# Adaptive-layernorm state-space layer with chunked scan and feed-forward block

A Trainium2 kernel in raw Bass, and a series of changes to it. Each change is traced through the code, then its result is given.

The kernel writes one instruction stream per engine inside a `Block`, and explicit semaphores order the streams. In each of two halves of 32 channel groups, `pe` doubles matrix powers through `PV` and `WP`, forms the convolution taps, and scans the chunk states, while `act` and `dve` evacuate PSUM and, with `gp`, build operands. `sp` stores the taps to `kscr` and reads them back as Toeplitz blocks into the three slots of `Tring`. For each group a state matmul opens `PS` bank `g % 4`, the `Tring` matmuls accumulate onto it, and `dve` moves the sum into `XY`. The last part runs units of two row tiles through normalisation, GELU, the output product and the feed-forward block, and `sp` stores them.

## The inputs

The reference program's inputs, by name, type and shape:

~~~text
L0_attn_x: float32 [1, 8192, 512]
L0_attn_A: float32 [512, 16, 16]
L0_attn_Bm: float32 [512, 16]
L0_attn_Cm: float32 [512, 16]
L0_attn_Dm: float32 [512]
L0_attn_ln_w: float32 [512]
L0_attn_ln_b: float32 [512]
L0_attn_W_out: float32 [512, 512]
L0_attn_b_out: float32 [512]
L0_ffn_Win: float32 [512, 64]
L0_ffn_bin_: float32 [64]
L0_ffn_W1: float32 [64, 16]
L0_ffn_b1: float32 [64, 16]
L0_ffn_W2: float32 [64, 16]
L0_ffn_b2: float32 [64]
L0_ffn_Wout: float32 [64, 512]
L0_ffn_bout: float32 [512]
L0_c: float32 [1, 512]
L0_wmod: float32 [512, 3072]
~~~

## The kernel

This version passes the check below. Parts that the changes do not touch are left out, as marked.

~~~python
import numpy as np
import concourse.bass as bass
from concourse import mybir
from contextlib import ExitStack
P = 128
D = 512
T = 8192
NS = 16
L = P
NC = T // L
GC = P // NS
NG = D // GC
HALVES = 2
HG = NG // HALVES
HD = D // HALVES
OCT = HG // 8
LEVELS = 7
PW = L
H0 = L - NC
SCANS = 6
STEPS = LEVELS * OCT
SSTEPS = SCANS * OCT
HSTEPS = STEPS + SSTEPS
QB = D // P
M = 64
INNER = 16
EPS = 1e-5
TPS = 4
NT = NC // TPS
TPU = 2
NU = NC // TPU
UW = TPU * P
XS = 8
FP = 2
LAG = 4
RELU_RING = 4
XR = 14
XC = 6
CB = 8
NB = NC // CB
MOD_STEP = 8
LNB = 4
LNA = 8
BDR = 4
BW = 4 * NS
QD = range(0, P, BW)
def adaln_ssm_kernel(nc, x_in, A_in, Bm_in, Cm_in, Dm_in, lnw_in, lnb_in, Wo_in, bo_in,
                     Win_in, bin_in, W1_in, b1_in, W2_in, b2_in, Wout_in, bout_in, c_in, wmod_in, out):
    f32 = mybir.dt.float32
    bf16 = mybir.dt.bfloat16
    ALU = mybir.AluOpType
    ACT = mybir.ActivationFunctionType
    AX = mybir.AxisListType
    kscr = nc.dram_tensor("kernel_taps", [D, 2 * L], f32, kind="Internal").ap()
    x_t = x_in[0].rearrange("(c p) d -> p c d", p=P)
    out_t = out[0].rearrange("(c p) d -> p c d", p=P)
    ctx = ExitStack()
    with ctx:
        def sb(name, shape, dt=f32):
            return ctx.enter_context(nc.sbuf_tensor(name, shape, dt))
        def sem(name):
            return ctx.enter_context(nc.semaphore(name))
        XY = sb("XY", [P, NB, D // 2, CB, 2])
        def column(c):
            return XY[:, c // CB, :, c % CB, :]
        def rows_of(ap):
            return ap.rearrange("p (i a) -> p i a", a=2)
        def pair_of(i):
            return XY[:, :, i, :, :].rearrange("p b c a -> p b (c a)")
        def channel(d):
            return XY[:, :, d // 2, :, d % 2]
        def flat_block(b):
            return XY[:, b, :, :, :].rearrange("p i c a -> p (i c a)")
        A0 = sb("arenaA", [P, 8736])
        PV = A0[:, 0:HG * 144].rearrange("p (g w) -> p g w", w=144)
        WP = A0[:, 4608:4608 + HG * 129].rearrange("p (g w) -> p g w", w=129)
# ... lines 77 to 79 left out
        UR = C0[:, 4096:5120]
        ROWS = sb("ROWS", [P, 4, D])
# ... lines 82 to 86 left out
        ST = sb("ST", [P, 3, NC])
        ccol = sb("ccol", [P, QB])
        DmT = sb("DmT", [P, QB])
        cbsb = sb("cbsb", [P, 2 * QB])
        lnwb = sb("lnwb", [P, 2 * QB])
        bs6 = sb("bs6", [P, 4, 6])
        half_neg = sb("half_neg", [P, 8])
        CA1, SA, GA, GB = (ROWS[:, i, :] for i in range(4))
        mean_x, rstd_x, nmr_x = (ST[:, i, :] for i in range(3))
        wm = [flat_block(4 + i // 2)[:, (i % 2) * 2048:(i % 2 + 1) * 2048].rearrange("p (k n) -> p k n", k=QB) for i in range(6)]
        crep = GB.rearrange("p (k m) -> p k m", k=4)
        bcn = bcs[:, 0:128]
        CST = bcs[:, 0:128]
        BCT = bcs[:, 128:256]
        CM = UR.rearrange("p (g c) -> p g c", c=4 * GC)
        Uring = C0[:, 5120:6144].rearrange("p (r w) -> p r w", r=2)
        ktz = C0[:, 6144:6656].rearrange("p (b w) -> p b w", b=2)
        BDH = UR.rearrange("p (r h c) -> p r h c", r=2, h=GC)
        Tring = C0[:, 5120:8192].rearrange("p (r h i) -> p r h i", r=3, h=GC)
        xst = [C0[:, 5120 + r * D:5120 + (r + 1) * D] for r in range(XC)]
        xst += [flat_block(NB - 1)[:, r * D:(r + 1) * D] for r in range(XR - XC)]
        def slot(c):
            return c % XR if c < NC - 2 else c - (NC - 2)
        def turn(c):
            return 16 * (c // XR + 1) if c < NC - 2 else 16 * ((NC - 3) // XR + 2)
        ktu = C0[:, 6656:6912].rearrange("p (b w) -> p b w", b=2)
        ktsa = C0[:, 6912:7168].rearrange("p (b w) -> p b w", b=2)
        kts = C0[:, 7168:7424]
        zT = A0[:, 0:2048].rearrange("p (r q t) -> p r q t", r=2, q=QB)
        x2T = A0[:, 2048:3072].rearrange("p (q t) -> p q t", q=QB)
        hatX = A0[:, 3072:4096].rearrange("p (t d) -> p t d", t=TPU)
        rr = A0[:, 4096:5120].rearrange("p (r t) -> p r t", r=RELU_RING)
        gS = GA.rearrange("p (r t) -> p r t", r=2)
        hatY = C0[:, 0:1024].rearrange("p (t d) -> p t d", t=TPU)
# ... lines 121 to 136 left out
        SB = b1f[:, 128:192]
# ... lines 138 to 149 left out
        PS = ctx.enter_context(nc.psum_tensor("PS", [P, 8, 512], f32))
        def pv_ps(r):
            return PS[:, 2 * r:2 * r + 2, :].rearrange("p b (s w) -> p (b s) w", w=128)
        def w_ps(r):
            return PS[:, 4 + r, :].rearrange("p (g w) -> p g w", w=64)
        S = {}
# ... lines 156 to 170 left out
        MOD_ORDER = [1, 0, 4, 3, 2, 5]
        H_A, H_B = range(INNER // 2), range(INNER // 2, INNER)
        def tiles_of(n):
            return range(NC * n // STEPS, NC * (n + 1) // STEPS)
        block = ctx.enter_context(nc.Block())
        @block.sync
        def _(sp):
            with nc.allow_non_contiguous_dma(reason="columns of a few hundred elements"):
                sp.dma_start(ccol[:, :], c_in[0].rearrange("(k p) -> p k", p=P)).then_inc(S["ld_c"], 16)
                sp.dma_start(bcn[0:64, :], Bm_in.rearrange("(g c) n -> g (c n)", c=GC)).then_inc(S["ld_bc"], 16)
                sp.dma_start(bcn[64:128, :], Cm_in.rearrange("(g c) n -> g (c n)", c=GC)).then_inc(S["ld_bc"], 16)
                wv = wmod_in.rearrange("(k p) n -> p k n", p=P)
            Av = A_in.rearrange("(g c) n m -> (c n) g m", c=GC)
            def load_A(half):
                sp.dma_start(PV[:, :, PW:PW + NS], Av[:, half * HG:(half + 1) * HG, :]).then_inc(S["ld_A"], 16)
            load_A(0)
            with nc.allow_non_contiguous_dma(reason="columns of a few hundred elements"):
# ... lines 188 to 190 left out
            def load_x(c):
                if c >= XR:
                    sp.wait_ge(S["xh_r"], (c - XR if c < NC - 2 else NC - 8 + slot(c)) + 1)
                sp.dma_start(xst[slot(c)], x_t[:, c, :]).then_inc(x_ld[slot(c)], 16)
            for c in range(NC):
# ... lines 196 to 200 left out
            def load_last_weights(g):
                with nc.allow_non_contiguous_dma(reason="columns of a few hundred elements"):
                    if g == 1:
                        sp.wait_ge(S["lvl_mm"], HALVES * HSTEPS)
                        sp.dma_start(WoN, Wo_in.rearrange("(o p) d -> p o d", p=P)).then_inc(S["ld_wo"], 16)
                    if g == 4:
                        sp.dma_start(WinS[:, :, :], Win_in.rearrange("(q p) m -> p q m", p=P)).then_inc(S["ld_w"], 16)
                    if g in (5, 6):
                        rows = slice(64 * (g - 5), 64 * (g - 4))
                        for dst, src in ((W1c, W1_in), (b1c, b1_in), (W2c, W2_in)):
                            sp.dma_start(dst[rows, :], src).then_inc(S["ld_w"], 16)
                    if g in (7, 8):
                        rows = slice(64 * (g - 7), 64 * (g - 6))
                        sp.dma_start(b2c[rows, :], b2_in.rearrange("(m a) -> m a", a=1)).then_inc(S["ld_w"], 16)
                        sp.dma_start(binc[rows, :], bin_in.rearrange("(m a) -> m a", a=1)).then_inc(S["ld_w"], 16)
                    if g == 11:
                        sp.wait_ge(S["wo_tr"], QB)
                        sp.dma_start(b1row, bo_in.partition_broadcast(P)).then_inc(S["ld_w"], 16)
                        sp.dma_start(b2row, bout_in.partition_broadcast(P)).then_inc(S["ld_w"], 16)
                    if g in (12, 13):
                        sp.dma_start(WoutN[64 * (g - 12):64 * (g - 11), :], Wout_in).then_inc(S["ld_w"], 16)
            for half in range(HALVES):
                if half:
                    sp.wait_ge(S["o_mm"], half * HG)
                    sp.wait_ge(S["bdh_r"], half * HG)
                    load_A(half)
                sp.wait_ge(S["kt_r"], 2 * (half + 1))
                sp.dma_start(kscr[half * HD:(half + 1) * HD, :].rearrange("(b p) w -> p b w", p=P), ktz).then_inc(S["k_saved"], 16)
                sp.wait_ge(S["k_saved"], 16 * (half + 1))
                sp.wait_ge(S["u_mm"], 8 * (half + 1))
                sp.wait_ge(S["yb_mm"], half + 1)
                for g in range(HG):
                    n = half * HG + g
                    if n >= 3:
                        sp.wait_ge(S["t_mm"], n - 2)
                    row = (half * HG + g) * GC
                    src = bass.AP(kscr.tensor, row * 2 * L, [[1, P], [2 * L, GC], [1, L]])
                    sp.dma_start(Tring[:, n % 3, :, :], src).then_inc(t_ld[n % 3], 16)
                    if half == HALVES - 1:
                        load_last_weights(g)
            sp.wait_ge(S["t_mm"], NG)
            sp.wait_ge(S["bdh_r"], NG)
            def load_unit(u):
                sp.dma_start(xr[u % XS], x_t[:, u * TPU:(u + 1) * TPU, :]).then_inc(xc_ld[u % XS], 16)
            for u in range(XS):
                if u == 0:
                    sp.wait_ge(S["prep_r"], 2)
                load_unit(u)
            for u in range(NU):
                b = u % XS
                sp.wait_ge(S["x3_r"], TPU * (u + 1))
                sp.dma_start(out_t[:, u * TPU:(u + 1) * TPU, :], xr[b]).then_inc(x_st[b], 16)
                if u + XS < NU:
# ... lines 254 to 258 left out
        def _(gp):
            nch = [0]
            def chain(ins):
                nch[0] += 1
                ins.then_inc(S["pchain"], 1)
                gp.wait_ge(S["pchain"], nch[0])
# ... lines 265 to 272 left out
            gp.affine_select(out=mask8[:, :], in_=mask8[:, :], compare_op=ALU.is_ge, fill=0.0, base=NS - 1,
                             pattern=[[NS, GC]], channel_multiplier=-1).then_inc(S["consts"], 1)
            gp.wait_ge(S["consts"], 3)
            def rstd_of(var, mean, rstd, nmr, w, done):
                chain(gp.tensor_scalar(rstd, var, EPS, 0.0, ALU.add, ALU.add))
                chain(gp.tensor_tensor(rstd, rstd, half_neg[:, 0:w], ALU.pow))
                chain(gp.tensor_tensor(nmr, mean, rstd, ALU.mult))
                gp.tensor_scalar(nmr, nmr, -1.0, 0.0, ALU.mult, ALU.add).then_inc(done, 1)
            def power_blocks(half, n):
                step = half * HSTEPS + n
# ... lines 283 to 291 left out
                gp.tensor_tensor(BDs[:, step % BDR, :, :].rearrange("p g (a m) -> p g a m", m=NS), src, msk,
                                 ALU.mult).then_inc(S["bdp_r"], 1)
            gp.wait_ge(S["par_r"], 6)
            for half in range(HALVES):
                base = half * HSTEPS
                for n in range(STEPS):
                    power_blocks(half, n)
                    if half == 0:
                        for c in tiles_of(n):
                            c1 = 0 if c == 0 else c + 2
                            if c1 % LNB == 0 and c1 < NC:
                                gp.wait_ge(S["bn_r"], c1 + LNB)
                                cc = slice(c1, c1 + LNB)
                                rstd_of(rstd_x[:, cc], mean_x[:, cc], rstd_x[:, cc], nmr_x[:, cc], LNB, S["rst_r"])
                    if half == 0 and n == STEPS - 4:
                        gp.wait_ge(S["cst_mm"], 1)
                        chain(gp.memset(suffix, 1.0))
                        gp.affine_select(out=suffix, in_=suffix, compare_op=ALU.is_ge, fill=0.0, base=0,
                                         pattern=[[-1, P]], channel_multiplier=1).then_inc(S["suf_r"], 1)
                    if n == STEPS - 2:
                        if half == 0:
                            gp.wait_ge(S["bct_ev"], 1)
                        else:
                            gp.wait_ge(S["o_mm"], half * HG)
                        chain(gp.memset(CM, 0.0))
                        for m in range(4):
                            cb = BCT[:, 64 + half * HG + m:64 + (half + 1) * HG:4].unsqueeze(2).to_broadcast([P, HG // 4, GC])
                            gp.tensor_tensor(CM[:, m::4, GC * m:GC * m + GC], cb,
                                             mask8[:, :].unsqueeze(1).to_broadcast([P, HG // 4, GC]), ALU.mult).then_inc(S["cm_r"], 1)
                if half == 0:
                    gp.wait_ge(S["xh_r"], NC)
                else:
                    gp.wait_ge(S["t_mm"], half * HG)
                gp.memset(ktz, 0.0).then_inc(S["kz_r"], 1)
                for i in range(OCT):
                    power_blocks(half, STEPS + i)
                gp.wait_ge(S["k_mm"], half + 1)
                gp.memset(BDH[:, :, :, 0:1], 0.0).then_inc(S["bz_r"], 1)
                for i in range(OCT, SSTEPS):
                    power_blocks(half, STEPS + i)
                for g in range(HG):
                    n = half * HG + g
                    if g % 8 == 0:
                        gp.wait_ge(S["scan_h"], half * SSTEPS + SSTEPS - OCT + g // 8 + 1)
                    if g >= 2:
                        gp.wait_ge(S["o_mm"], n - 1)
                    gp.tensor_tensor(BDH[:, g % 2, :, 1:NC], PV[:, g, H0:H0 + NC - 1].unsqueeze(1).to_broadcast([P, GC, NC - 1]),
                                     mask8[:, :].unsqueeze(2).to_broadcast([P, GC, NC - 1]), ALU.mult).then_inc(S["bdh_r"], 1)
            def rstd_y(v):
                gp.wait_ge(S["yst"], v + 1)
                if v >= 2:
                    gp.wait_ge(S["yh_r"], TPS * (v - 1))
                rstd_of(mvy[:, :, 1], mvy[:, :, 0], sy[:, v % 2, 0, :], sy[:, v % 2, 1, :], TPS, S["yr_r"])
            def residual(u):
                gp.wait_ge(xc_ld[u % XS], 16 * (u // XS + 1))
                for t in range(TPU):
                    c = TPU * u + t
                    chain(gp.tensor_scalar(tmp, xr[u % XS][:, t, :], rstd_x[:, c:c + 1], nmr_x[:, c:c + 1], ALU.mult, ALU.add))
                    chain(gp.tensor_tensor(tmp, tmp, Grow, ALU.mult))
                    gp.tensor_tensor(xr[u % XS][:, t, :], xr[u % XS][:, t, :], tmp, ALU.add).then_inc(S["xres_r"], 1)
                    gp.wait_ge(S["xres_r"], c + 1)
            gp.wait_ge(S["prep_r"], 2)
            rstd_y(0)
# ... lines 355 to 368 left out
        def _(act):
            act.wait_ge(S["ld_c"], 16)
            act.activation(ccol[:, :], ccol[:, :], ACT.Silu).then_inc(S["silu_r"], 1)
            act.wait_ge(S["bct_mm"], 1)
            act.activation(BCT, PS[:, 7, 0:128], ACT.Copy).then_inc(S["bct_ev"], 1)
            act.wait_ge(S["bct_ev"], 1)
            def normalise_x(c):
                act.wait_ge(S["rst_r"], c // LNB + 1)
                if c % CB == 0 and 4 <= c // CB < 7:
                    act.wait_ge(S["mod_mm"], 2 * (c // CB - 3))
                if c == NC - CB:
                    act.wait_ge(S["xh_r"], NC - CB)
                act.activation(column(c), rows_of(xst[slot(c)]), ACT.Identity, scale=rstd_x[:, c:c + 1],
                               bias=nmr_x[:, c:c + 1]).then_inc(S["xh_r"], 1)
            for half in range(HALVES):
                base = half * HSTEPS
                if half:
                    act.wait_ge(S["o_mm"], half * HG)
                    act.wait_ge(S["bdh_r"], half * HG)
                act.activation(PV[:, :, PW - 1], BCT[:, half * HG:(half + 1) * HG], ACT.Copy).then_inc(S["v0_r"], 1)
                act.activation(WP[:, :, L], BCT[:, 64 + half * HG:64 + (half + 1) * HG], ACT.Copy).then_inc(S["v0_r"], 1)
                for c in tiles_of(0) if half == 0 else ():
                    normalise_x(c)
                for n in range(STEPS):
                    if half == 0 and n + 1 < STEPS:
                        for c in tiles_of(n + 1):
                            normalise_x(c)
                    k, o, r, w = n // OCT, n % OCT, (base + n) % 2, 2 ** (n // OCT)
                    if half == 0 and n == STEPS - 4:
                        act.wait_ge(S["cst_mm"], 1)
                        act.activation(CST, PS[:, 6, 0:128], ACT.Copy).then_inc(S["cst_ev"], 1)
                    act.wait_ge(S["lvl_mm"], base + n + 1)
                    act.activation(PV[:, 8 * o:8 * o + 8, PW:PW + NS], pv_ps(r)[:, :, w:w + NS], ACT.Copy)
                    act.activation(PV[:, 8 * o:8 * o + 8, PW - 2 * w:PW - w], pv_ps(r)[:, :, 0:w], ACT.Copy)
                    act.activation(WP[:, 8 * o:8 * o + 8, L + 1 - 2 * w:L + 1 - w], w_ps(r)[:, :, 0:w], ACT.Copy).then_inc(S["lvl_ev"], 1)
                act.wait_ge(S["w128_mm"], half + 1)
                act.activation(WP[:, :, 0], PS[:, 5, 0:HG], ACT.Copy).then_inc(S["w128_ev"], 1)
                for q in range(8):
                    n = 8 * half + q
# ... lines 408 to 413 left out
                    if q == 5:
                        act.wait_ge(S["ktt_mm"], half + 1)
                        act.activation(kts, PS[:, 4, HD:2 * HD], ACT.Copy).then_inc(S["ktt_ev"], 1)
                act.wait_ge(S["yb_mm"], half + 1)
                act.wait_ge(S["sv_r"], half + 1)
                act.activation(PV[:, :, 0:GC], PS[:, 5, HD:2 * HD].rearrange("p (g h) -> p g h", h=GC), ACT.Copy).then_inc(S["yb_ev"], 1)
                for i in range(SSTEPS):
                    k, o, n = i // OCT, i % OCT, base + STEPS + i
                    r = n % 2
                    act.wait_ge(S["lvl_mm"], n + 1)
                    act.activation(PV[:, 8 * o:8 * o + 8, PW:PW + NS], pv_ps(r)[:, :, NC:NC + NS], ACT.Copy).then_inc(S["lvl_ev"], 1)
            def yhat(u):
                v = u * TPU // TPS
                act.wait_ge(S["yr_r"], v + 1)
                if u >= 1:
                    act.wait_ge(S["ty_mm"], 2 * u)
                for t in range(TPU):
                    i = (u * TPU + t) % TPS
                    act.activation(rows_of(hatY[:, t, :]), column(u * TPU + t), ACT.Identity, scale=sy[:, v % 2, 0, i:i + 1],
                                   bias=sy[:, v % 2, 1, i:i + 1]).then_inc(S["yh_r"], 1)
            def gelu(u):
                if u >= 2:
                    act.wait_ge(S["o1_mm"], TPU * (u - 1))
                for q in range(QB):
                    act.wait_ge(S["ty_mm"], 2 * u + q // 2 + 1)
                    act.activation(zT[:, u % 2, q, :].rearrange("p (t i) -> p t i", i=P),
                                   PS[:, q // 2, (q % 2) * UW:(q % 2 + 1) * UW].rearrange("p (t i) -> p t i", i=P)[:, :, ::-1],
                                   ACT.Gelu, scale=lnwb[:, q:q + 1], bias=lnwb[:, QB + q:QB + q + 1]).then_inc(S["gelu_r"], 1)
            def xhat2(u):
                act.wait_ge(S["x2rs"], u + 1)
                if u >= 1:
                    act.wait_ge(S["tx_mm"], 2 * u)
                for t in range(TPU):
                    act.activation(hatX[:, t, :], xr[u % XS][:, t, :], ACT.Identity, scale=s2[:, u % 2, 0, t:t + 1],
                                   bias=s2[:, u % 2, 1, t:t + 1]).then_inc(S["xh2_r"], 1)
            def x2_columns(u, bs):
                if u >= 1:
                    act.wait_ge(S["s_mm"], u)
                for b in bs:
                    act.wait_ge(S["tx_mm"], 2 * u + b + 1)
                    act.activation(x2T[:, 2 * b:2 * b + 2, :].rearrange("p q t -> p (q t)"), PS[:, 4, :],
                                   ACT.Copy).then_inc(S["xT_r"], 1)
            def relus(p, hs):
                act.wait_ge(S["s_mm"], FP * (p + 1))
                for h in hs:
                    n = INNER * p + h
                    if n >= RELU_RING:
                        act.wait_ge(S["ffn_r"], n - RELU_RING + 1)
                    act.activation(rr[:, h % RELU_RING, :], PS[:, 5, 0:FP * P], ACT.Relu, scale=W1c[:, h:h + 1],
                                   bias=b1c[:, h:h + 1]).then_inc(S["relu_r"], 1)
# ... lines 464 to 486 left out
        def _(dve):
            nch = [0]
            def chain(ins):
                nch[0] += 1
                ins.then_inc(S["dchain"], 1)
                dve.wait_ge(S["dchain"], nch[0])
            dve.wait_ge(S["silu_r"], 1)
            dve.tensor_copy(crep, ccol[:, :].unsqueeze(2).to_broadcast([P, QB, P])).then_inc(S["crep_r"], 1)
            dve.wait_ge(S["consts"], 3)
            for e in range(2):
                dve.reduce_sum(par[:, e:e + 1], mask8[:, e::2], AX.X).then_inc(S["par_r"], 1)
            for e in range(4):
                dve.reduce_sum(par4[:, e:e + 1], mask8[:, e::4], AX.X).then_inc(S["par_r"], 1)
            dve.wait_ge(S["par_r"], 6)
            dve.reduce_sum(em[:, 0:GC], ident[:, :].rearrange("p (j c) -> p c j", c=GC), AX.X).then_inc(S["em_r"], 1)
            dve.reduce_sum(em[:, GC:], ident[:, :].rearrange("p (j c) -> p j c", c=GC), AX.X).then_inc(S["em_r"], 1)
            dve.wait_ge(S["em_r"], 2)
            dve.tensor_copy(spread.rearrange("p (c n) -> p c n", n=NS), em[:, 0:GC].unsqueeze(2).to_broadcast([P, GC, NS])).then_inc(S["pick_r"], 1)
            def mod_rows(which):
                for i in which:
# ... lines 507 to 535 left out
            def stats_x(c):
                dve.wait_ge(x_ld[slot(c)], turn(c))
                if c >= 4:
                    dve.wait_ge(S["bn_r"], c - 3)
                chain(dve.bn_stats(bs6[:, c % 4, :], xst[slot(c)]))
                dve.bn_aggr(ST[:, 0:2, c], bs6[:, c % 4, :]).then_inc(S["bn_r"], 1)
            def power_mats(half, n):
                step = half * HSTEPS + n
                if step >= BDR:
                    dve.wait_ge(S["lvl_mm"], step - BDR + 1)
                dve.wait_ge(S["bdp_r"], step + 1)
                dve.transpose(BDTs[:, step % BDR, :, :], BDs[:, step % BDR, :, :]).then_inc(S["bdt_r"], 1)
            def y_out(n, g):
                dve.wait_ge(S["t_mm"], n + 1)
                if g == 0:
                    dve.wait_ge(S["yb_ev"], n // HG + 1)
                i = n * GC // 2
                for a in range(2):
                    dst = XY[:, :, i:i + GC // 2, :, a].rearrange("p b i c -> p i b c")
                    src = PS[:, g % 4, :].rearrange("p (i a b c) -> p a i b c", a=2, b=NB, c=CB)[:, a, :, :, :]
                    row = PV[:, g, a:GC:2].unsqueeze(2).unsqueeze(3).to_broadcast([P, GC // 2, NB, CB])
                    ins = dve.tensor_tensor(dst, src, row, ALU.add)
                ins.then_inc(S["y_ev"], 1)
            def split_row(row, dst, k):
                up = PS[:, 7, :]
                if k < 2:
                    chain(dve.tensor_copy(part, row))
                    chain(dve.tensor_copy(up, part))
                    chain(dve.scalar_tensor_tensor(out=row, in0=up, scalar=em[:, k:k + 1], in1=row, op0=ALU.mult, op1=ALU.add))
                else:
                    chain(dve.tensor_scalar(dst, row, em[:, 2:3], None, ALU.mult))
# ... lines 567 to 596 left out
            for half in range(HALVES):
                base = half * HSTEPS
                for n in range(STEPS):
# ... lines 600 to 603 left out
                    if half == 0:
# ... lines 605 to 609 left out
                        if n == MOD_STEP + 12:
                            dve.tensor_tensor(picked.rearrange("p (s j) -> p s j", j=NS), casa[:, :].unsqueeze(2).to_broadcast([P, 2 * QB, NS]),
                                              em[:, GC:].unsqueeze(1).to_broadcast([P, 2 * QB, NS]), ALU.mult).then_inc(S["pick_r"], 1)
                for i in range(OCT):
                    power_mats(half, STEPS + i)
                if half == 0:
                    dve.wait_ge(S["cst_ev"], 1)
                    for a in range(2):
                        dve.tensor_scalar(parca[:, a, :], CST[:, 0:NG], par[:, a:a + 1], None, ALU.mult).then_inc(S["parca_r"], 1)
                dve.wait_ge(S["lvl_ev"], base + STEPS)
                sums = SB[:, half * HG:(half + 1) * HG]
# ... lines 621 to 630 left out
                for b in range(2):
                    dve.tensor_scalar(ktz[:, b, 0:L], ktu[:, b, :], casa[:, 2 * half + b:2 * half + b + 1], None, ALU.mult).then_inc(S["kt_r"], 1)
                for b in range(2):
                    dve.tensor_scalar(ktsa[:, b, :], ktu[:, b, :], casa[:, QB + 2 * half + b:QB + 2 * half + b + 1], None,
                                      ALU.mult).then_inc(S["ksa_r"], 1)
                dve.wait_ge(S["parca_r"], 2)
                dve.wait_ge(S["sv_r"], half + 1)
# ... lines 638 to 660 left out
                for g in range(HG):
                    if half == HALVES - 1 and 7 <= g < 7 + QB:
                        q = g - 7
                        dve.wait_ge(S["wo_tr"], q + 1)
                        dve.tensor_tensor(WoT[:, q, :], PS[:, 6 + q % 2, :], GA, ALU.mult).then_inc(S["wo_ev"], 1)
                    y_out(half * HG + g, g)
                    if half == HALVES - 1:
# ... lines 668 to 715 left out
            def second_residual(u):
                for t in range(TPU):
                    n = TPU * u + t
                    x3 = xr[u % XS][:, t, :]
                    dve.wait_ge(S["o2_mm"], n + 1)
                    dve.wait_ge(S["xh2_r"], n + 1)
                    dve.tensor_tensor(x3, x3, PS[:, 6 + t, :], ALU.add).then_inc(S["x3_r"], 1)
            dve.wait_ge(S["y_ev"], NG)
            y_stats(0, range(TPS))
            y_stats(1, range(TPS))
# ... lines 726 to 740 left out
        def _(pe):
# ... lines 742 to 746 left out
            def mod_row(i):
                j = MOD_ORDER[i]
                pe.wait_ge(ld_wm[j], 16)
                if i:
                    pe.wait_ge(S["mod_ev"], i)
                for k in range(QB):
                    mm = pe.matmul(PS[:, 6 + i % 2, :], crep[:, k, :], wm[i][:, k, :], start=(k == 0), stop=(k == QB - 1))
                mm.then_inc(S["mod_mm"], 1)
            for half in range(HALVES):
                base = half * HSTEPS
                pe.wait_ge(S["v0_r"], 2 * (half + 1))
                if half:
                    pe.wait_ge(S["y_ev"], half * HG)
                for n in range(STEPS):
                    k, o, r, w = n // OCT, n % OCT, (base + n) % 2, 2 ** (n // OCT)
# ... lines 762 to 764 left out
                    if half == 0 and n == STEPS - 6:
                        pe.wait_ge(S["pick_r"], 2)
                        pe.matmul(PS[:, 6, 0:128], spread, picked, start=True, stop=True).then_inc(S["cst_mm"], 1)
                    pe.wait_ge(S["bdt_r"], base + n + 1)
                    if base + n >= 2:
                        pe.wait_ge(S["lvl_ev"], base + n - 1)
                    for j in range(8):
# ... lines 772 to 775 left out
                        for e in QD:
                            mm = pe.matmul(w_ps(r)[e:e + BW, j, 0:w], BDs[e:e + BW, b, j, :], WP[e:e + BW, g, L + 1 - w:L + 1],
                                           start=True, stop=True)
                    mm.then_inc(S["lvl_mm"], 1)
                pe.wait_ge(S["lvl_ev"], base + STEPS)
                pe.wait_ge(S["cm_r"], 4 * (half + 1))
                for b in range(2):
                    for m in range(4):
                        for e in range(4):
                            g = (4 * b + e) * 4 + m
                            mm = pe.matmul(PS[32 * e:32 * e + 32, 4, b * P:(b + 1) * P], CM[:, g, :], PV[:, g, 0:L],
                                           start=(m == 0), stop=(m == 3))
                mm.then_inc(S["k_mm"], 1)
                pe.wait_ge(S["bdt_r"], base + STEPS + OCT)
                for g in range(HG):
                    for e in QD:
                        mm = pe.matmul(PS[e:e + BW, 5, g:g + 1], BDs[e:e + BW, (base + STEPS + g // 8) % BDR, g % 8, :],
                                       WP[e:e + BW, g, L:L + 1], start=True, stop=True)
                mm.then_inc(S["w128_mm"], 1)
                def input_mats(q):
                    n = 8 * half + q
                    if q >= 2:
                        pe.wait_ge(S["ut_ev"], n - 1)
                    for i in range(4):
                        mm = pe.transpose(PS[:, 6 + q % 2, i * P:(i + 1) * P], PV[:, 4 * q + i, 0:L], ident[:, :])
                    mm.then_inc(S["ut_mm"], 1)
                if half == 0:
                    pe.wait_ge(S["cst_ev"], 1)
                    pe.wait_ge(S["xh_r"], NC)
                input_mats(0)
                for q in range(8):
# ... lines 807 to 812 left out
                    for i in range(4):
                        for e in range(4):
                            d = (half * HG + 4 * q + i) * GC + 2 * e
                            mm = pe.matmul(PS[32 * e:32 * e + 32, q % 4, i * P:(i + 1) * P],
                                           Uring[:, q % 2, i * P + 32 * e:i * P + 32 * e + 32], pair_of(d // 2),
                                           start=True, stop=True)
                    mm.then_inc(S["u_mm"], 1)
                    if q == 4:
                        pe.wait_ge(S["ksa_r"], 2 * (half + 1))
                        for b in range(2):
                            mm = pe.transpose(PS[:, 4, HD + b * P:HD + (b + 1) * P], ktsa[:, b, :], ident[:, :])
                        mm.then_inc(S["ktt_mm"], 1)
                pe.wait_ge(S["ktt_ev"], half + 1)
                pe.wait_ge(S["suf_r"], 1)
                pe.matmul(PS[:, 5, HD:2 * HD], suffix, kts, start=True, stop=True).then_inc(S["yb_mm"], 1)
                pe.wait_ge(S["u_ev"], 8 * half + 6)
                for i in range(SSTEPS):
# ... lines 830 to 835 left out
                    for j in range(8):
                        g = 8 * o + j
                        for e in QD:
                            mm = pe.matmul(pv_ps(n % 2)[e:e + BW, j, 0:NS + NC], BDTs[e:e + BW, n % BDR, j, :],
                                           PV[e:e + BW, g, H0:PW + NS], start=True, stop=True)
                    mm.then_inc(S["lvl_mm"], 1)
                pe.wait_ge(S["scan_h"], (half + 1) * SSTEPS)
                pe.wait_ge(S["w128_ev"], half + 1)
                for g in range(HG):
                    n = half * HG + g
                    if half == HALVES - 1 and 6 <= g < 6 + QB:
                        q = g - 6
                        pe.wait_ge(S["ld_wo"], 16)
                        if q >= 2:
                            pe.wait_ge(S["wo_ev"], q - 1)
                        for o in range(QB):
                            mm = pe.transpose(PS[:, 6 + q % 2, o * P:(o + 1) * P], WoN[:, o, q * P:(q + 1) * P], ident[:, :])
                        mm.then_inc(S["wo_tr"], 1)
                    if half == HALVES - 1 and g == 18:
                        pe.wait_ge(S["ld_w"], 16 * 15)
                        for r in range(2):
                            for q in range(QB):
                                mm = pe.matmul(PS[64 * r:64 * r + 64, 5, 0:1], WinS[:, q, :], cbsb[:, 4 + q:5 + q], start=(q == 0), stop=(q == QB - 1))
                        mm.then_inc(S["prep_mm"], 1)
                    if g >= 4:
                        pe.wait_ge(S["y_ev"], n - 3)
                    pe.wait_ge(S["bdh_r"], n + 1)
                    if g == 0:
                        pe.wait_ge(S["bz_r"], half + 1)
                    pe.matmul(PS[:, g % 4, :], WP[:, g, 0:L], BDH[:, g % 2, :, :], start=True, stop=False,
                              skip_group_check=True).then_inc(S["o_mm"], 1)
                    pe.wait_ge(t_ld[n % 3], 16 * (n // 3 + 1))
                    for h in range(GC):
                        for a in range(0, P, 64):
                            mm = pe.matmul(PS[a:a + 64, g % 4, h * NC:(h + 1) * NC], Tring[:, n % 3, h, a:a + 64], channel(n * GC + h),
                                           start=False, stop=(h == GC - 1), skip_group_check=True)
                    mm.then_inc(S["t_mm"], 1)
            pe.wait_ge(S["wo_ev"], QB)
            pe.wait_ge(S["y_ev"], NG)
            pe.wait_ge(S["prep_r"], 2)
            def t_y(u, b):
                pe.wait_ge(S["yh_r"], TPU * (u + 1))
                if u >= 1:
                    pe.wait_ge(S["gelu_r"], QB * (u - 1) + 2 * (b + 1))
                for q in (2 * b, 2 * b + 1):
                    for t in range(TPU):
                        i = (q % 2) * UW + t * P
                        mm = pe.transpose(PS[:, b, i:i + P], hatY[:, t, q * P:(q + 1) * P], ident[:, :])
                mm.then_inc(S["ty_mm"], 1)
            def out1(u, t, qs):
                n = TPU * u + t
                if qs[0] == 0:
                    pe.wait_ge(S["gelu_r"], QB * (u + 1))
                    if u >= 1:
                        pe.wait_ge(S["x2_r"], n - TPU + 1)
                for q in qs:
                    pe.matmul(PS[:, 2 + t, :], zT[:, u % 2, q, t * P:(t + 1) * P], WoT[:, q, :], start=(q == 0), stop=False)
                if qs[-1] == QB - 1:
                    pe.matmul(PS[:, 2 + t, :], ones_bf[0:3, :], bias1[0:3, :], start=False, stop=True).then_inc(S["o1_mm"], 1)
            def t_x(u, b):
                pe.wait_ge(S["xh2_r"], TPU * (u + 1))
                if 2 * u + b >= 1:
                    pe.wait_ge(S["xT_r"], 2 * u + b)
                for q in (2 * b, 2 * b + 1):
                    for t in range(TPU):
                        i = (q % 2) * UW + t * P
                        mm = pe.transpose(PS[:, 4, i:i + P], hatX[:, t, q * P:(q + 1) * P], ident[:, :])
                mm.then_inc(S["tx_mm"], 1)
            def s_prod(u):
                pe.wait_ge(S["xT_r"], 2 * (u + 1))
                if u >= FP:
                    pe.wait_ge(S["relu_r"], INNER * (u // FP))
                for q in range(QB):
                    for a in range(2):
                        x = x2T[:, q, :].rearrange("p (t a i) -> p a t i", a=2, i=M)[:, a, :, :]
                        mm = pe.matmul(PS[M * a:M * a + M, 5, (u % FP) * P:(u % FP + 1) * P], WinS[:, q, :], x,
                                       start=(q == 0), stop=(q == QB - 1))
                mm.then_inc(S["s_mm"], 1)
            def out2(u):
                pe.wait_ge(S["ffn_r"], INNER * (u // FP + 1))
                if u >= 1:
                    pe.wait_ge(S["x3_r"], TPU * u)
                for t in range(TPU):
                    i = (u % FP) * P + t * M
                    for a in range(2):
                        pe.matmul(PS[M * a:M * a + M, 6 + t, :], gS[M * a:M * a + M, (u // FP) % 2, i:i + M], WoutS[M * a:M * a + M, :],
                                  start=True, stop=False)
                for t in range(TPU):
                    pe.matmul(PS[:, 6 + t, :], ones_bf[0:3, :], bias2[0:3, :], start=False, stop=True).then_inc(S["o2_mm"], 1)
            t_y(0, 0)
            t_y(0, 1)
            for u in range(NU + LAG):
# ... lines 928 to 946 left out
                if u % 2 == 0 and 2 <= u <= NU:
                    s_prod(u - 1)
def scan_add(dve, S, PV, pv_ps, half, base, i, ALU):
    k, o, n = i // OCT, i % OCT, base + STEPS + i
    w = 2 ** k
    dve.wait_ge(S["lvl_ev"], n + 1)
    st = PV[:, 8 * o:8 * o + 8, H0 + w:H0 + NC]
    dve.tensor_tensor(st, st, pv_ps(n % 2)[:, :, 0:NC - w], ALU.add).then_inc(S["scan_h"], 1)
_INS = ['L0_attn_x', 'L0_attn_A', 'L0_attn_Bm', 'L0_attn_Cm', 'L0_attn_Dm', 'L0_attn_ln_w', 'L0_attn_ln_b',
        'L0_attn_W_out', 'L0_attn_b_out', 'L0_ffn_Win', 'L0_ffn_bin_', 'L0_ffn_W1', 'L0_ffn_b1', 'L0_ffn_W2',
        'L0_ffn_b2', 'L0_ffn_Wout', 'L0_ffn_bout', 'L0_c', 'L0_wmod']
def kernel(**inputs):
# ... lines 959 to 964 left out
    for name in _INS:
        a = _np.ascontiguousarray(inputs[name])
        arrays[f"in_{name}"] = a
        args.append(nc.dram_tensor(f"in_{name}", a.shape, _mybir.dt.from_np(a.dtype), kind="ExternalInput").ap())
    res = nc.dram_tensor("out_0", (1, T, D), _mybir.dt.float32, kind="ExternalOutput").ap()
# ... lines 970 to 973 left out
~~~

## The check

Each version is built for the chip and then run in the instruction-level simulator with its race detector on. The run must end, and the outputs must be finite and agree with the reference within bounds. A version can fail by a data race (a PSUM bank conflict among them), a semaphore race, a deadlock, NaN or inf, wrong values, a read of memory that it has not written, or a refusal by the build. The simulator fills memory that was never written with NaN and refuses most reads of bytes that still belong to an earlier tile.

## Change 1, to the kernel above

~~~diff
--- before.py
+++ after.py
@@ -51,7 +51,7 @@
     ALU = mybir.AluOpType
     ACT = mybir.ActivationFunctionType
     AX = mybir.AxisListType
-    kscr = nc.dram_tensor("kernel_taps", [D, 2 * L], f32, kind="Internal").ap()
+    kscr = nc.dram_tensor("kernel_taps", [D // 2, 2 * L, 2], f32, kind="Internal").ap()
     x_t = x_in[0].rearrange("(c p) d -> p c d", p=P)
     out_t = out[0].rearrange("(c p) d -> p c d", p=P)
     ctx = ExitStack()
@@ -101,8 +101,8 @@
         CM = UR.rearrange("p (g c) -> p g c", c=4 * GC)
         Uring = C0[:, 5120:6144].rearrange("p (r w) -> p r w", r=2)
         ktz = C0[:, 6144:6656].rearrange("p (b w) -> p b w", b=2)
-        BDH = UR.rearrange("p (r h c) -> p r h c", r=2, h=GC)
-        Tring = C0[:, 5120:8192].rearrange("p (r h i) -> p r h i", r=3, h=GC)
+        BDH = UR.rearrange("p (r h c) -> p r h c", r=4, h=4)
+        Tring = C0[:, 5120:8192].rearrange("p (r h i a) -> p r h i a", r=3, h=GC // 2, a=2)
         xst = [C0[:, 5120 + r * D:5120 + (r + 1) * D] for r in range(XC)]
         xst += [flat_block(NB - 1)[:, r * D:(r + 1) * D] for r in range(XR - XC)]
         def slot(c):
@@ -225,17 +225,22 @@
                     sp.wait_ge(S["bdh_r"], half * HG)
                     load_A(half)
                 sp.wait_ge(S["kt_r"], 2 * (half + 1))
-                sp.dma_start(kscr[half * HD:(half + 1) * HD, :].rearrange("(b p) w -> p b w", p=P), ktz).then_inc(S["k_saved"], 16)
-                sp.wait_ge(S["k_saved"], 16 * (half + 1))
+                with nc.allow_non_contiguous_dma(reason="taps of two channels side by side"):
+                    for b in range(2):
+                        first = (half * 2 + b) * M
+                        for a in range(2):
+                            sp.dma_start(kscr[first:first + M, 0:L, a], ktz[a:P:2, b, 0:L]).then_inc(S["k_saved"], 16)
+                tail = kscr[half * P:(half + 1) * P, L:2 * L, :].rearrange("i w a -> i (w a)").rearrange("i (b x) -> i b x", b=2)
+                sp.dma_start(tail, ktz[:, :, L:2 * L]).then_inc(S["k_saved"], 16)
+                sp.wait_ge(S["k_saved"], 80 * (half + 1))
                 sp.wait_ge(S["u_mm"], 8 * (half + 1))
                 sp.wait_ge(S["yb_mm"], half + 1)
                 for g in range(HG):
                     n = half * HG + g
                     if n >= 3:
                         sp.wait_ge(S["t_mm"], n - 2)
-                    row = (half * HG + g) * GC
-                    src = bass.AP(kscr.tensor, row * 2 * L, [[1, P], [2 * L, GC], [1, L]])
-                    sp.dma_start(Tring[:, n % 3, :, :], src).then_inc(t_ld[n % 3], 16)
+                    src = bass.AP(kscr.tensor, n * GC * 2 * L, [[2, P], [4 * L, GC // 2], [1, 2 * L]])
+                    sp.dma_start(Tring[:, n % 3, :, :, :].rearrange("p h i a -> p h (i a)"), src).then_inc(t_ld[n % 3], 16)
                     if half == HALVES - 1:
                         load_last_weights(g)
             sp.wait_ge(S["t_mm"], NG)
@@ -333,10 +338,10 @@
                     n = half * HG + g
                     if g % 8 == 0:
                         gp.wait_ge(S["scan_h"], half * SSTEPS + SSTEPS - OCT + g // 8 + 1)
-                    if g >= 2:
-                        gp.wait_ge(S["o_mm"], n - 1)
-                    gp.tensor_tensor(BDH[:, g % 2, :, 1:NC], PV[:, g, H0:H0 + NC - 1].unsqueeze(1).to_broadcast([P, GC, NC - 1]),
-                                     mask8[:, :].unsqueeze(2).to_broadcast([P, GC, NC - 1]), ALU.mult).then_inc(S["bdh_r"], 1)
+                    if g >= 4:
+                        gp.wait_ge(S["o_mm"], n - 3)
+                    gp.tensor_tensor(BDH[:, g % 4, :, 1:NC], PV[:, g, H0:H0 + NC - 1].unsqueeze(1).to_broadcast([P, 4, NC - 1]),
+                                     par4[:, :].unsqueeze(2).to_broadcast([P, 4, NC - 1]), ALU.mult).then_inc(S["bdh_r"], 1)
             def rstd_y(v):
                 gp.wait_ge(S["yst"], v + 1)
                 if v >= 2:
@@ -857,18 +862,24 @@
                             for q in range(QB):
                                 mm = pe.matmul(PS[64 * r:64 * r + 64, 5, 0:1], WinS[:, q, :], cbsb[:, 4 + q:5 + q], start=(q == 0), stop=(q == QB - 1))
                         mm.then_inc(S["prep_mm"], 1)
-                    if g >= 4:
-                        pe.wait_ge(S["y_ev"], n - 3)
-                    pe.wait_ge(S["bdh_r"], n + 1)
                     if g == 0:
                         pe.wait_ge(S["bz_r"], half + 1)
-                    pe.matmul(PS[:, g % 4, :], WP[:, g, 0:L], BDH[:, g % 2, :, :], start=True, stop=False,
-                              skip_group_check=True).then_inc(S["o_mm"], 1)
+                    if g % 2 == 0:
+                        if g >= 4:
+                            pe.wait_ge(S["y_ev"], n - 2)
+                        pe.wait_ge(S["bdh_r"], n + 2)
+                        for i in range(2):
+                            for e in range(2):
+                                gi, ci = g + e, slice(256 * (i ^ e), 256 * (i ^ e) + 256)
+                                ri = slice(BW * (i ^ e), BW * (i ^ e) + BW)
+                                mm = pe.matmul(PS[:, gi % 4, ci], WP[ri, gi, 0:L], BDH[ri, gi % 4, :, :], start=True, stop=False,
+                                               skip_group_check=True)
+                        mm.then_inc(S["o_mm"], 2)
                     pe.wait_ge(t_ld[n % 3], 16 * (n // 3 + 1))
                     for h in range(GC):
                         for a in range(0, P, 64):
-                            mm = pe.matmul(PS[a:a + 64, g % 4, h * NC:(h + 1) * NC], Tring[:, n % 3, h, a:a + 64], channel(n * GC + h),
-                                           start=False, stop=(h == GC - 1), skip_group_check=True)
+                            mm = pe.matmul(PS[a:a + 64, g % 4, h * NC:(h + 1) * NC], Tring[:, n % 3, h // 2, a:a + 64, h % 2],
+                                           channel(n * GC + h), start=False, stop=(h == GC - 1), skip_group_check=True)
                     mm.then_inc(S["t_mm"], 1)
             pe.wait_ge(S["wo_ev"], QB)
             pe.wait_ge(S["y_ev"], NG)
~~~

The change stores taps of channel pairs interleaved in `kscr` and `Tring`, makes `BDH` a ring of four, and splits each state matmul into two 64-row halves issued over pairs of groups. Two things are to be checked: whether the two half matmuls into one `PS` bank are ordered and keep each other's columns accumulating, and whether the `kscr` writes and `Tring` reads agree on the interleaved layout.

For an even `g` four matmuls are issued: group `g` on rows 0–63, group `g + 1` on rows 64–127, group `g` on rows 64–127, group `g + 1` on rows 0–63. The first and third both write all 128 partitions of bank `g % 4`, columns 0–255 and 256–511. Only the fourth carries `mm.then_inc(S["o_mm"], 2)`, and no wait stands between them.

The Trainium skill's PSUM page says that different row tiles may not access one bank at the same time and that software must synchronise them; disjoint columns do not help. At `g = 0` the two writes to bank 0 are therefore unordered, a data race. Both also carry `start=True`, and by the same page the second clears the first half's written bits, so a later product there replaces the sum. That fault raises no error, so the unordered pair is met first.

The taps agree: tap w of channel a lies at 2w + a, `Tring` reads 256 elements from 2p, and five stores give `k_saved` its 80.

Verdict: it fails with a data race.

Result: the version failed with a data race.

~~~text
PsumBankConflict: PSUM bank conflict (core 0): PE WRITE(PS) and the earlier PE WRITE(PS) both use PSUM bank 0, partitions 0-31, and nothing orders them: the earlier instruction is PE instruction #1566 and engine PE is only synchronized with PE instructions through #1565. PSUM collision: two Tensor Engine matmuls from different row tiles (stationary operands at SBUF partitions 0 and 64, tiling mode 64x128) write the same PSUM bank quadrant (partitions 0-127 and 0-127) without ordering. The PE array runs different row tiles of one tiling mode concurrently; on trn2 this is NRT error 1004 (PSUM_COLLISION) at 4 or more fp32 columns per matmul and silently wrong sums at 1-2 columns. Order the two with a semaphore wait, or put them on different banks. (neuron-cc's scheduler fences such pairs, in a pass concourse does not run; Tile serializes the accesses to each PSUM bank.)
[cut]
~~~

## Change 2, to the kernel above

~~~diff
--- before.py
+++ after.py
@@ -51,7 +51,7 @@
     ALU = mybir.AluOpType
     ACT = mybir.ActivationFunctionType
     AX = mybir.AxisListType
-    kscr = nc.dram_tensor("kernel_taps", [D, 2 * L], f32, kind="Internal").ap()
+    kscr = nc.dram_tensor("kernel_taps", [D // 2, 2 * L, 2], f32, kind="Internal").ap()
     x_t = x_in[0].rearrange("(c p) d -> p c d", p=P)
     out_t = out[0].rearrange("(c p) d -> p c d", p=P)
     ctx = ExitStack()
@@ -101,8 +101,8 @@
         CM = UR.rearrange("p (g c) -> p g c", c=4 * GC)
         Uring = C0[:, 5120:6144].rearrange("p (r w) -> p r w", r=2)
         ktz = C0[:, 6144:6656].rearrange("p (b w) -> p b w", b=2)
-        BDH = UR.rearrange("p (r h c) -> p r h c", r=2, h=GC)
-        Tring = C0[:, 5120:8192].rearrange("p (r h i) -> p r h i", r=3, h=GC)
+        BDH = UR.rearrange("p (r h c) -> p r h c", r=4, h=4)
+        Tring = C0[:, 5120:8192].rearrange("p (r h i a) -> p r h i a", r=3, h=GC // 2, a=2)
         xst = [C0[:, 5120 + r * D:5120 + (r + 1) * D] for r in range(XC)]
         xst += [flat_block(NB - 1)[:, r * D:(r + 1) * D] for r in range(XR - XC)]
         def slot(c):
@@ -221,21 +221,26 @@
                         sp.dma_start(WoutN[64 * (g - 12):64 * (g - 11), :], Wout_in).then_inc(S["ld_w"], 16)
             for half in range(HALVES):
                 if half:
-                    sp.wait_ge(S["o_mm"], half * HG)
+                    sp.wait_ge(S["o_mm"], 2 * half * HG)
                     sp.wait_ge(S["bdh_r"], half * HG)
                     load_A(half)
                 sp.wait_ge(S["kt_r"], 2 * (half + 1))
-                sp.dma_start(kscr[half * HD:(half + 1) * HD, :].rearrange("(b p) w -> p b w", p=P), ktz).then_inc(S["k_saved"], 16)
-                sp.wait_ge(S["k_saved"], 16 * (half + 1))
+                with nc.allow_non_contiguous_dma(reason="taps of two channels side by side"):
+                    for b in range(2):
+                        first = (half * 2 + b) * M
+                        for a in range(2):
+                            sp.dma_start(kscr[first:first + M, 0:L, a], ktz[a:P:2, b, 0:L]).then_inc(S["k_saved"], 16)
+                tail = kscr[half * P:(half + 1) * P, L:2 * L, :].rearrange("i w a -> i (w a)").rearrange("i (b x) -> i b x", b=2)
+                sp.dma_start(tail, ktz[:, :, L:2 * L]).then_inc(S["k_saved"], 16)
+                sp.wait_ge(S["k_saved"], 80 * (half + 1))
                 sp.wait_ge(S["u_mm"], 8 * (half + 1))
                 sp.wait_ge(S["yb_mm"], half + 1)
                 for g in range(HG):
                     n = half * HG + g
                     if n >= 3:
                         sp.wait_ge(S["t_mm"], n - 2)
-                    row = (half * HG + g) * GC
-                    src = bass.AP(kscr.tensor, row * 2 * L, [[1, P], [2 * L, GC], [1, L]])
-                    sp.dma_start(Tring[:, n % 3, :, :], src).then_inc(t_ld[n % 3], 16)
+                    src = bass.AP(kscr.tensor, n * GC * 2 * L, [[2, P], [4 * L, GC // 2], [1, 2 * L]])
+                    sp.dma_start(Tring[:, n % 3, :, :, :].rearrange("p h i a -> p h (i a)"), src).then_inc(t_ld[n % 3], 16)
                     if half == HALVES - 1:
                         load_last_weights(g)
             sp.wait_ge(S["t_mm"], NG)
@@ -312,7 +317,7 @@
                         if half == 0:
                             gp.wait_ge(S["bct_ev"], 1)
                         else:
-                            gp.wait_ge(S["o_mm"], half * HG)
+                            gp.wait_ge(S["o_mm"], 2 * half * HG)
                         chain(gp.memset(CM, 0.0))
                         for m in range(4):
                             cb = BCT[:, 64 + half * HG + m:64 + (half + 1) * HG:4].unsqueeze(2).to_broadcast([P, HG // 4, GC])
@@ -333,10 +338,10 @@
                     n = half * HG + g
                     if g % 8 == 0:
                         gp.wait_ge(S["scan_h"], half * SSTEPS + SSTEPS - OCT + g // 8 + 1)
-                    if g >= 2:
-                        gp.wait_ge(S["o_mm"], n - 1)
-                    gp.tensor_tensor(BDH[:, g % 2, :, 1:NC], PV[:, g, H0:H0 + NC - 1].unsqueeze(1).to_broadcast([P, GC, NC - 1]),
-                                     mask8[:, :].unsqueeze(2).to_broadcast([P, GC, NC - 1]), ALU.mult).then_inc(S["bdh_r"], 1)
+                    if g >= 4:
+                        gp.wait_ge(S["o_mm"], 4 * ((n - 4) // 2 + 1))
+                    gp.tensor_tensor(BDH[:, g % 4, :, 1:NC], PV[:, g, H0:H0 + NC - 1].unsqueeze(1).to_broadcast([P, 4, NC - 1]),
+                                     par4[:, :].unsqueeze(2).to_broadcast([P, 4, NC - 1]), ALU.mult).then_inc(S["bdh_r"], 1)
             def rstd_y(v):
                 gp.wait_ge(S["yst"], v + 1)
                 if v >= 2:
@@ -857,18 +862,25 @@
                             for q in range(QB):
                                 mm = pe.matmul(PS[64 * r:64 * r + 64, 5, 0:1], WinS[:, q, :], cbsb[:, 4 + q:5 + q], start=(q == 0), stop=(q == QB - 1))
                         mm.then_inc(S["prep_mm"], 1)
-                    if g >= 4:
-                        pe.wait_ge(S["y_ev"], n - 3)
-                    pe.wait_ge(S["bdh_r"], n + 1)
                     if g == 0:
                         pe.wait_ge(S["bz_r"], half + 1)
-                    pe.matmul(PS[:, g % 4, :], WP[:, g, 0:L], BDH[:, g % 2, :, :], start=True, stop=False,
-                              skip_group_check=True).then_inc(S["o_mm"], 1)
+                    if g % 2 == 0:
+                        if g >= 4:
+                            pe.wait_ge(S["y_ev"], n - 2)
+                        pe.wait_ge(S["bdh_r"], n + 2)
+                        for i in range(2):
+                            if i:
+                                pe.wait_ge(S["o_mm"], 2 * n + 2)
+                            for e in range(2):
+                                gi, ci = g + e, slice(256 * (i ^ e), 256 * (i ^ e) + 256)
+                                ri = slice(BW * (i ^ e), BW * (i ^ e) + BW)
+                                pe.matmul(PS[:, gi % 4, ci], WP[ri, gi, 0:L], BDH[ri, gi % 4, :, :], start=(i == 0), stop=False,
+                                          skip_group_check=True).then_inc(S["o_mm"], 1)
                     pe.wait_ge(t_ld[n % 3], 16 * (n // 3 + 1))
                     for h in range(GC):
                         for a in range(0, P, 64):
-                            mm = pe.matmul(PS[a:a + 64, g % 4, h * NC:(h + 1) * NC], Tring[:, n % 3, h, a:a + 64], channel(n * GC + h),
-                                           start=False, stop=(h == GC - 1), skip_group_check=True)
+                            mm = pe.matmul(PS[a:a + 64, g % 4, h * NC:(h + 1) * NC], Tring[:, n % 3, h // 2, a:a + 64, h % 2],
+                                           channel(n * GC + h), start=False, stop=(h == GC - 1), skip_group_check=True)
                     mm.then_inc(S["t_mm"], 1)
             pe.wait_ge(S["wo_ev"], QB)
             pe.wait_ge(S["y_ev"], NG)
~~~

The change interleaves channel-pair taps in `kscr` and `Tring`, splits state matmuls into 64-row halves with an `o_mm` wait between them, and counts `o_mm` per matmul. Two things are to be checked: whether every `o_mm` threshold, including `act`'s `half * HG`, still covers the accesses it guards, and whether the `start=(i == 0)` halves leave both column ranges of the `PS` bank ready for accumulation.

`o_mm` now rises once per matmul: four per pair of groups, 64 per half. `load_A` and the `CM` memset wait for `2 * half * HG` = 64. `BDH` slot `g % 4` waits for `4 * ((n - 4) // 2 + 1)`, the count once the pair holding group n - 4 is done. Inside a pair the two `i = 0` matmuls bring the count to `2 * n + 2`, so each bank's two row tiles run one after the other.

`act` still waits for 32, and its wait for `bdh_r` = 32 follows the wait of `gp` for 56 at `g = 31`, so eight first-half matmuls can still be open. Those read `WP[ri, gi, 0:L]`, columns 0 to 127; `act` writes `WP[:, :, L]`, column 128, and `PV` column 127. The scan that used `PV` column 127 is over, because `bdh_r` = 32 follows `scan_h` = 24.

The first half matmul writes 128 partitions, so by the Trainium skill's PSUM page its start clears the written bits of the whole bank. The second finds its 256 columns clear, overwrites them and sets their bits. Every `start=False` `Tring` product then adds.

Verdict: it passes the check.

Result: the version passed the check.

## Change 3, on top of change 2

This one passes the check and is taken as given; some later changes start from it.

~~~diff
--- before.py
+++ after.py
@@ -221,7 +221,7 @@
                         sp.dma_start(WoutN[64 * (g - 12):64 * (g - 11), :], Wout_in).then_inc(S["ld_w"], 16)
             for half in range(HALVES):
                 if half:
-                    sp.wait_ge(S["o_mm"], 2 * half * HG)
+                    sp.wait_ge(S["o_mm"], half * HG)
                     sp.wait_ge(S["bdh_r"], half * HG)
                     load_A(half)
                 sp.wait_ge(S["kt_r"], 2 * (half + 1))
@@ -388,7 +388,7 @@
             for half in range(HALVES):
                 base = half * HSTEPS
                 if half:
-                    act.wait_ge(S["o_mm"], half * HG)
+                    act.wait_ge(S["o_mm"], 2 * half * HG)
                     act.wait_ge(S["bdh_r"], half * HG)
                 act.activation(PV[:, :, PW - 1], BCT[:, half * HG:(half + 1) * HG], ACT.Copy).then_inc(S["v0_r"], 1)
                 act.activation(WP[:, :, L], BCT[:, 64 + half * HG:64 + (half + 1) * HG], ACT.Copy).then_inc(S["v0_r"], 1)
@@ -874,7 +874,7 @@
                             for e in range(2):
                                 gi, ci = g + e, slice(256 * (i ^ e), 256 * (i ^ e) + 256)
                                 ri = slice(BW * (i ^ e), BW * (i ^ e) + BW)
-                                pe.matmul(PS[:, gi % 4, ci], WP[ri, gi, 0:L], BDH[ri, gi % 4, :, :], start=(i == 0), stop=False,
+                                pe.matmul(PS[:, gi % 4, ci], WP[ri, gi, 0:L], BDH[ri, gi % 4, :, :], start=True, stop=False,
                                           skip_group_check=True).then_inc(S["o_mm"], 1)
                     pe.wait_ge(t_ld[n % 3], 16 * (n // 3 + 1))
                     for h in range(GC):
~~~

## Change 4, on top of change 3

~~~diff
--- before.py
+++ after.py
@@ -874,7 +874,7 @@
                             for e in range(2):
                                 gi, ci = g + e, slice(256 * (i ^ e), 256 * (i ^ e) + 256)
                                 ri = slice(BW * (i ^ e), BW * (i ^ e) + BW)
-                                pe.matmul(PS[:, gi % 4, ci], WP[ri, gi, 0:L], BDH[ri, gi % 4, :, :], start=True, stop=False,
+                                pe.matmul(PS[:, gi % 4, ci], WP[ri, gi, 0:L], BDH[ri, gi % 4, :, :], start=(i == 0), stop=False,
                                           skip_group_check=True).then_inc(S["o_mm"], 1)
                     pe.wait_ge(t_ld[n % 3], 16 * (n // 3 + 1))
                     for h in range(GC):
~~~

The change sets `start` on the state half matmuls to `(i == 0)`, so that only the first one into each `PS` bank starts a group. Two things are to be checked: whether the second half matmul overwrites rather than adds to what its columns held before, and whether the `Tring` matmuls then accumulate onto both column halves of the bank.

In bank `gi % 4` the `i = 0` matmul writes 128 partitions and 256 columns: columns 0–255 for an even group, 256–511 for an odd one. From `g = 4` on, the earlier group in that bank had set the bits of all 512 columns, and `pe.wait_ge(S["y_ev"], n - 2)` holds the new start until `dve` has read its sums. The Trainium skill's PSUM page gives a first matmul the whole 2 KiB bank on every quadrant it writes as its zero region. The other 256 columns are thus left with old data and clear bits. `pe.wait_ge(S["o_mm"], 2 * n + 2)` puts the `i = 1` matmul after that clearing, and with `start=False` on clear bits it overwrites and sets.

All 512 columns now hold a state product and a set bit. The `Tring` matmuls cover eight ranges of `NC` = 64 columns on two 64-partition halves, all with `start=False`, so each adds once. Before `dve` reads the bank no other start reaches it: the next pair uses the other two banks, `WoN` transposes use 6 and 7, and the `WinS` product uses 5.

Verdict: it passes the check.

Result: the version passed the check.

## Change 5, on top of change 3

~~~diff
--- before.py
+++ after.py
@@ -221,7 +221,7 @@
                         sp.dma_start(WoutN[64 * (g - 12):64 * (g - 11), :], Wout_in).then_inc(S["ld_w"], 16)
             for half in range(HALVES):
                 if half:
-                    sp.wait_ge(S["o_mm"], half * HG)
+                    sp.wait_ge(S["o_mm"], 2 * half * HG)
                     sp.wait_ge(S["bdh_r"], half * HG)
                     load_A(half)
                 sp.wait_ge(S["kt_r"], 2 * (half + 1))
@@ -317,7 +317,7 @@
                         if half == 0:
                             gp.wait_ge(S["bct_ev"], 1)
                         else:
-                            gp.wait_ge(S["o_mm"], 2 * half * HG)
+                            gp.wait_ge(S["o_mm"], half * HG)
                         chain(gp.memset(CM, 0.0))
                         for m in range(4):
                             cb = BCT[:, 64 + half * HG + m:64 + (half + 1) * HG:4].unsqueeze(2).to_broadcast([P, HG // 4, GC])
~~~

The change raises the `o_mm` threshold before `load_A` to `2 * half * HG` and lowers the one before the second half's `CM` memset to `half * HG`. Two things are to be checked: whether all first-half state matmuls have read `BDH` before `CM` overwrites the shared `UR`, and whether `o_mm` reaches the raised threshold without needing anything `sp` issues after it.

`CM` and `BDH` both view all 1,024 columns of `UR`. A first half raises `o_mm` to 64, and `gp` had already waited for 4 * 14 = 56 at `g = 31`, so the wait for 32 adds nothing. What comes before the memset is `power_blocks(1, 26)`, step 78, which rewrites `BDs` slot 78 % 4 = 2. `power_mats` reads that slot for step 74 only after `lvl_mm` reaches 71. These lines are untouched and the version it starts from is free of races, so the rewrite stands behind that read.

The first half supplies 52 of `lvl_mm`; 71 needs 19 second-half batches, which `pe` issues after all 64 state matmuls. By the Trainium skill's TensorE page matmuls complete in program order, so every `BDH` read is over.

For `load_A`, the last first-half pair waits for `bdh_r` = 32, `y_ev` = 28 and the preceding groups' `Tring` loads. `sp` issued those loads in its first-half loop, and the other two counts come from `gp` and `dve` work on the first half. Nothing there needs the second `load_A`, so `o_mm` reaches 64.

Verdict: it passes the check.

Result: the version passed the check.

## Change 6, on top of change 2

~~~diff
--- before.py
+++ after.py
@@ -317,7 +317,7 @@
                         if half == 0:
                             gp.wait_ge(S["bct_ev"], 1)
                         else:
-                            gp.wait_ge(S["o_mm"], 2 * half * HG)
+                            gp.wait_ge(S["o_mm"], half * HG)
                         chain(gp.memset(CM, 0.0))
                         for m in range(4):
                             cb = BCT[:, 64 + half * HG + m:64 + (half + 1) * HG:4].unsqueeze(2).to_broadcast([P, HG // 4, GC])
@@ -388,7 +388,7 @@
             for half in range(HALVES):
                 base = half * HSTEPS
                 if half:
-                    act.wait_ge(S["o_mm"], half * HG)
+                    act.wait_ge(S["o_mm"], 2 * half * HG)
                     act.wait_ge(S["bdh_r"], half * HG)
                 act.activation(PV[:, :, PW - 1], BCT[:, half * HG:(half + 1) * HG], ACT.Copy).then_inc(S["v0_r"], 1)
                 act.activation(WP[:, :, L], BCT[:, 64 + half * HG:64 + (half + 1) * HG], ACT.Copy).then_inc(S["v0_r"], 1)
~~~

The change lowers the `o_mm` threshold before the second half's `CM` memset to `half * HG` and raises `act`'s threshold before its second-half `PV` and `WP` writes to `2 * half * HG`. Two things are to be checked: whether `act`'s wait can be met without work that depends on those writes, and whether every first-half read of `BDH` precedes the memset of `CM` in `UR`.

`act` now waits for 64, four `o_mm` increments for each of 16 first-half pairs. The last pair, at `g = 30`, waits for `bdh_r` = 32 and `y_ev` = 28. `bdh_r` rests on `scan_h`, whose `lvl_ev` counts `act` gave before leaving its first half. `y_out` rests on `yb_ev` = 1, also given earlier, and on `Tring` loads from the first-half loop of `sp`. None of these needs the second-half `v0_r`, so the wait is met.

The `CM` memset covers all 1,024 columns of `UR`, the same as `BDH`. Its wait for 32 is already satisfied, since `gp` waited for 56 at `g = 31`; eight matmuls could still be open. Before the memset, though, `power_blocks(1, 26)`, step 78, rewrites `BDs` slot 2. `dve.transpose` reads that slot for step 74 behind `lvl_mm` = 71, and the version it starts from, free of races, cannot let the rewrite pass that read. The first half gives 52 of the 71, so `pe` is past its 64 state matmuls, which by the Trainium skill's TensorE page complete in program order.

Verdict: it passes the check.

Result: the version passed the check.

## Change 7, on top of change 3

~~~diff
--- before.py
+++ after.py
@@ -221,7 +221,7 @@
                         sp.dma_start(WoutN[64 * (g - 12):64 * (g - 11), :], Wout_in).then_inc(S["ld_w"], 16)
             for half in range(HALVES):
                 if half:
-                    sp.wait_ge(S["o_mm"], half * HG)
+                    sp.wait_ge(S["o_mm"], 2 * half * HG)
                     sp.wait_ge(S["bdh_r"], half * HG)
                     load_A(half)
                 sp.wait_ge(S["kt_r"], 2 * (half + 1))
@@ -239,8 +239,9 @@
                     n = half * HG + g
                     if n >= 3:
                         sp.wait_ge(S["t_mm"], n - 2)
-                    src = bass.AP(kscr.tensor, n * GC * 2 * L, [[2, P], [4 * L, GC // 2], [1, 2 * L]])
-                    sp.dma_start(Tring[:, n % 3, :, :, :].rearrange("p h i a -> p h (i a)"), src).then_inc(t_ld[n % 3], 16)
+                    row = (half * HG + g) * GC
+                    src = bass.AP(kscr.tensor, row * 2 * L, [[1, P], [2 * L, GC], [1, L]])
+                    sp.dma_start(Tring[:, n % 3, :, :], src).then_inc(t_ld[n % 3], 16)
                     if half == HALVES - 1:
                         load_last_weights(g)
             sp.wait_ge(S["t_mm"], NG)
~~~

The change raises the `o_mm` threshold before `load_A` and makes the `Tring` load read `kscr` with the per-channel pattern `[[1, P], [2 * L, GC], [1, L]]` into `Tring[:, n % 3, :, :]`. Two things are to be checked: whether `o_mm` reaches `2 * half * HG` before `sp` must proceed, and whether that source matches `Tring`'s shape and the pair-interleaved order of `kscr`.

The first half raises `o_mm` by four for each of 16 pairs, which is 64. The matmuls need `Tring` loads that `sp` has already issued in its first-half loop, so the wait for `2 * half * HG` is met without the second `load_A`.

In `kscr`, `[D // 2, 2 * L, 2]`, tap w of channel a lies at 2w + a in a pair's run of 512 elements. `pe` reads `Tring[:, n % 3, h // 2, a:a + 64, h % 2]`, so partition p at position i must hold tap p + i, from offset 2(p + i) + a. The new source starts partition p at offset p and takes eight runs of 128 at a step of 256. Both sides count 1,024 elements per partition, but run 2j lands in positions 0–63 of pair j and run 2j + 1 in positions 64–127.

At p = 1, i = 0, a = 0 the slot gets offset 1, tap 0 of the other channel, where tap 1 of its own belongs. Every odd run starts at 256 + p, in taps 128 and up, which are the zeros of `ktz[:, :, L:2 * L]`. Half the positions of every Toeplitz block become zero and most others hold wrong taps, so the convolution and the output are wrong.

Verdict: it gives wrong values.

Result: the version gave wrong values.

~~~text
output 0 (1, 8192, 512): relative error 1.708e-01 (under 2e-2 is asked for); farthest at (0, 4544, 290): -0.8015923500061035 for 0.39019453525543213
~~~
